# A change to a kernel

A Trainium2 kernel in Tile for eight cores. Each change is traced through the code before it is run; then its result is given, and at the end why.

## The inputs

From the reference program:

~~~python
kernel_name = 'mk_xattn_ffn_d1_seqx_r8_136057'
~~~

The reference program's inputs, by name, type and shape, before any split over the cores:

~~~text
x: bfloat16 [16, 128, 256]
ctx_1024: bfloat16 [16, 128, 128]
fside_BxSx2_0: bfloat16 [16, 128, 2]
L0_xattn_Wq: bfloat16 [256, 256]
L0_xattn_Wkv: bfloat16 [128, 512]
L0_xattn_Wout: bfloat16 [256, 256]
L0_xattn_bout: bfloat16 [256]
L0_ffn_W1: bfloat16 [1024, 256]
L0_ffn_b1: bfloat16 [1024]
L0_ffn_W2: bfloat16 [256, 1024]
L0_ffn_b2: bfloat16 [256]
L0_ffn_s_act1: bfloat16 [1]
L0_ffn_s_act2: bfloat16 [1]
~~~

## The kernel

This version passes the check below.

~~~python
import math
import concourse.bass as bass
from concourse import mybir
F32 = mybir.dt.float32
BF16 = mybir.dt.bfloat16
I32 = mybir.dt.int32
ALU = mybir.AluOpType
ACTF = mybir.ActivationFunctionType
AX = mybir.AxisListType
MAGIC = 1.5 * 2.0**23
NB = 2
CORES = ("core_a", "core_b", "hbm")
GROUPS = [list(range(8))]
SCALE = 1.0 / math.sqrt(8.0)
DEN_LO, DEN_HI = 1e-15, 1e15
def input_shard_spec():
    return {
        "x": (CORES, None, None),
        "ctx_1024": (CORES, None, None),
        "fside_BxSx2_0": (CORES, None, None),
        "L0_ffn_W1": (CORES, None),
        "L0_ffn_W2": (None, CORES),
    }
def kernel(tc, ins, outs):
    nc = tc.nc
    x, ctx, pos = ins["x"], ins["ctx_1024"], ins["fside_BxSx2_0"]
    Wq, Wkv, Wout, bout = (ins["L0_xattn_" + k] for k in ("Wq", "Wkv", "Wout", "bout"))
    W1, b1, W2, b2 = (ins["L0_ffn_" + k] for k in ("W1", "b1", "W2", "b2"))
    s1, s2 = ins["L0_ffn_s_act1"], ins["L0_ffn_s_act2"]
    out = outs[0]
    v, act, pool, pe = nc.vector, nc.scalar, nc.gpsimd, nc.tensor
    with (
        tc.tile_pool(name="sb", bufs=1) as sb,
        tc.tile_pool(name="work", bufs=2) as wk,
        tc.tile_pool(name="psl", bufs=2, space=bass.MemoryType.PSUM) as psl,
        tc.tile_pool(name="psm", bufs=2, space=bass.MemoryType.PSUM) as psm,
        tc.tile_pool(name="pso", bufs=1, space=bass.MemoryType.PSUM) as pso,
    ):
        def T(shape, dt, name):
            return sb.tile(shape, dt, name=name)
        def mm_ps(shape, dt, name):
            return psm.tile(shape, dt, name=name, tag="mm")
        x_sb = T([128, NB, 256], BF16, "x_sb")
        ctx_sb = T([128, NB, 128], BF16, "ctx_sb")
        pos_sb = T([128, NB, 2], BF16, "pos_sb")
        wq_sb = T([128, 2, 256], BF16, "wq_sb")
        wkv_sb = T([128, 512], BF16, "wkv_sb")
        wo_sb = T([128, 2, 256], BF16, "wo_sb")
        w12 = T([128, 2, 256], BF16, "w12")
        b1_sb = T([8, 128], BF16, "b1_sb")
        b2_sb = T([128, 256], BF16, "b2_sb")
        bo_sb = T([1, 256], BF16, "bo_sb")
        ss = T([128, 2], BF16, "ss")
        ident = T([128, 128], BF16, "ident")
        m16 = T([128, 4, 4], BF16, "m16")
        m4 = T([128, 4], BF16, "m4")
        mask = T([128, 4, 128], BF16, "mask")
        neg192 = T([128, 256], BF16, "neg192")
        neg128 = T([128, 128], BF16, "neg128")
        ones_row = T([2, 128], BF16, "ones_row")
        c128 = T([128, 1], F32, "c128")
        c192 = T([128, 1], F32, "c192")
        magic = T([128, 2], F32, "magic")
        mhalf = T([128, 1], F32, "mhalf")
        s24 = T([24, 3, 8], BF16, "s24")
        s8 = T([24, 8], BF16, "s8")
        sel = T([24, 8, 128], BF16, "sel")
        vaug = T([128, NB, 32, 9], BF16, "vaug")
        avt = pso.tile([128, 512], F32, name="avt")
        xb = pso.tile([128, 512], F32, name="xb")
        av = avt[:, 0:288].rearrange("p (h e) -> p h e", e=9)
        def constants():
            v.memset(neg192[:], -192.0)
            v.memset(neg128[:], -128.0)
            pool.memset(ident[:], 1.0)
            pool.affine_select(out=ident[:], in_=ident[:], pattern=[[-1, 128]], base=0,
                               channel_multiplier=1, compare_op=ALU.is_equal, fill=0.0)
            v.memset(m16[:], 1.0)
            pool.affine_select(out=m16[:], in_=m16[:], pattern=[[-32, 4], [-8, 4]], base=0,
                               channel_multiplier=1, compare_op=ALU.is_ge, fill=0.0)
            pool.affine_select(out=m16[:], in_=m16[:], pattern=[[32, 4], [8, 4]], base=7,
                               channel_multiplier=-1, compare_op=ALU.is_ge, fill=0.0)
            v.memset(ones_row[:], 1.0)
            v.memset(c128[:], 128.0)
            v.memset(c192[:], 192.0)
            v.memset(magic[:, 0:1], MAGIC)
            v.memset(magic[:, 1:2], -MAGIC)
            v.memset(mhalf[:], -0.5)
            v.memset(vaug[:, :, :, 8:9], 1.0)
            v.memset(s24[:], 1.0)
            pool.affine_select(out=s24[:], in_=s24[:], pattern=[[-8, 3], [-1, 8]], base=0,
                               channel_multiplier=1, compare_op=ALU.is_equal, fill=0.0)
            v.tensor_reduce(out=m4[:], in_=m16[:].rearrange("p g j -> p j g"), axis=AX.X, op=ALU.max)
            pool.tensor_copy(mask[:], m4[:].unsqueeze(2).to_broadcast([128, 4, 128]))
            v.tensor_reduce(out=s8[:], in_=s24[:].rearrange("p i t -> p t i"), axis=AX.X, op=ALU.max)
            v.tensor_copy(sel[:], s8[:].unsqueeze(2).to_broadcast([24, 8, 128]))
        def warm(n, cols=224):
            for _ in range(n):
                pe.matmul(avt[:, 288:288 + cols], lhsT=neg128[:], rhs=neg192[:, 0:cols], start=True, stop=True)
        ang = T([128, NB, 2, 2, 2, 2], F32, "ang")
        angk = T([128, NB, 2, 8], F32, "angk")
        sck = T([128, NB, 2, 16, 8], BF16, "sck")
        scq = T([128, NB, 2, 16, 8], BF16, "scq")
        def angles():
            pos_bc = pos_sb[:].unsqueeze(3).to_broadcast([128, NB, 2, 2])
            for c in range(2):
                for f in range(2):
                    v.tensor_scalar(out=ang[:, :, c, :, f], in0=pos_bc, scalar1=(1.0, 0.01)[f] / (2 * math.pi),
                                    scalar2=(0.25, 0.0)[c], op0=ALU.mult, op1=ALU.add)
            angv = ang[:].rearrange("n b c p f s -> n b c (p f s)")
            v.tensor_scalar(out=angk[:], in0=angv, scalar1=MAGIC, scalar2=-MAGIC, op0=ALU.add, op1=ALU.add)
            v.tensor_tensor(out=angk[:], in0=angv, in1=angk[:], op=ALU.subtract)
            for b in range(NB):
                act.activation(sck[:, b], angk[:, b].unsqueeze(2).to_broadcast([128, 2, 16, 8]), ACTF.Sin, scale=2 * math.pi)
        def scale_tables(eng, b):
            eng.tensor_scalar(out=scq[:, b], in0=sck[:, b], scalar1=rstd[:, b:b + 1], scalar2=None, op0=ALU.mult)
        xn = T([128, NB, 256], BF16, "xn")
        mv = T([128, NB, 2], F32, "mv")
        rstd = T([128, NB], F32, "rstd")
        sts = T([128, NB, 6], F32, "sts")
        def ln1_aggr(b):
            v.bn_aggr(mv[:, b], sts[:, b])
        def ln1_rstd(b):
            v.tensor_scalar(out=rstd[:, b:b + 1], in0=mv[:, b, 1:2], scalar1=1e-5, scalar2=None, op0=ALU.add)
            pool.tensor_tensor(out=rstd[:, b:b + 1], in0=rstd[:, b:b + 1], in1=mhalf[:], op=ALU.pow)
        def ln1(b):
            ln1_aggr(b)
            ln1_rstd(b)
        def center(eng, b):
            eng.tensor_scalar(out=xn[:, b], in0=x_sb[:, b], scalar1=mv[:, b, 0:1], scalar2=None, op0=ALU.subtract)
        tabs = T([128, NB, 2, 2, 128], BF16, "tabs")
        xT = T([128, NB, 2, 128], BF16, "xT")
        cT = T([128, NB, 128], BF16, "cT")
        kblk = T([128, NB, 2, 4, 128], BF16, "kblk")
        qprod = T([128, NB, 2, 2, 128], BF16, "qprod")
        kprod = T([128, NB, 2, 2, 128], BF16, "kprod")
        kr = T([128, NB, 2, 128], BF16, "kr")
        wks = T([128, 256], BF16, "wks")
        wqs = T([128, 512], BF16, "wqs")
        wq_flat = wq_sb[:].rearrange("p k m -> p (k m)")
        def swap(eng, dst, src, s):
            d = dst.rearrange("p (m s) -> p m s", s=2)[:, :, s:s + 1]
            o = src.rearrange("p (m s) -> p m s", s=2)[:, :, 1 - s:2 - s]
            if s == 0:
                eng.tensor_scalar(out=d, in0=o, scalar1=-1.0, scalar2=None, op0=ALU.mult)
            else:
                eng.tensor_copy(d, o)
        def tables(b, which):
            tps = mm_ps([128, len(which), 2, 128], BF16, f"tabps{b}{which[0]}")
            for n, i in enumerate(which):
                for c in range(2):
                    pe.transpose(tps[:, n, c], (scq, sck)[i][:, b, c].rearrange("n r d -> n (r d)"), ident[:])
            return tps
        def k_tables():
            tps = mm_ps([128, NB, 2, 128], BF16, "ktabps")
            for b in range(NB):
                for c in range(2):
                    pe.transpose(tps[:, b, c], sck[:, b, c].rearrange("n r d -> n (r d)"), ident[:])
            return tps
        def x_transpose(b):
            xtp = mm_ps([128, 2, 128], BF16, f"xtp{b}")
            for k in range(2):
                pe.transpose(xtp[:, k], xn[:, b, k * 128:(k + 1) * 128], ident[:])
            return xtp
        def k_proj(ps, b, t):
            for s in range(2):
                pe.matmul(ps[:, s], lhsT=(wkv_sb, wks)[s][:, t * 128:(t + 1) * 128], rhs=cT[:, b], start=True, stop=True)
        def q_proj(ps, b, t):
            for s in range(2):
                for k in range(2):
                    w = wq_flat if s == 0 else wqs[:]
                    pe.matmul(ps[:, s], lhsT=w[:, k * 256 + t * 128:k * 256 + (t + 1) * 128], rhs=xT[:, b, k],
                              start=(k == 0), stop=(k == 1))
        def rot(dst, ps, b, i, t):
            v.tensor_tensor(out=dst[:, b, t], in0=ps, in1=tabs[:, b, i], op=ALU.mult)
        def rot2(dst, ps, b, i):
            v.tensor_tensor(out=dst[:, b], in0=ps, in1=tabs[:, b, i].unsqueeze(1).to_broadcast([128, 2, 2, 128]), op=ALU.mult)
        qr = T([128, NB, 2, 128], BF16, "qr")
        def q_add(b, t0, t1):
            v.tensor_tensor(out=qr[:, b, t0:t1], in0=qprod[:, b, t0:t1, 0], in1=qprod[:, b, t0:t1, 1], op=ALU.add)
        def k_add(b, t0, t1):
            v.tensor_tensor(out=kr[:, b, t0:t1], in0=kprod[:, b, t0:t1, 0], in1=kprod[:, b, t0:t1, 1], op=ALU.add)
        def k_mask(eng, b, t0, t1):
            n = t1 - t0
            eng.tensor_tensor(out=kblk[:, b, t0:t1], in0=kr[:, b, t0:t1].unsqueeze(2).to_broadcast([128, n, 4, 128]),
                              in1=mask[:].unsqueeze(1).to_broadcast([128, n, 4, 128]), op=ALU.mult)
        def v_proj(b):
            vps = mm_ps([128, 256], F32, f"vps{b}")
            pe.matmul(vps[:], lhsT=cT[:, b], rhs=wkv_sb[:, 256:512], start=True, stop=True)
            return vps
        def v_copy(eng, b, vps):
            (eng.tensor_copy if eng is v else eng.copy)(vaug[:, b, :, 0:8], vps[:].rearrange("n (h e) -> n h e", e=8))
        mx = T([128, 2], BF16, "mx")
        mxall = T([128, 8, 2], BF16, "mxall")
        wpay = T([128, 512], BF16, "wpay")
        w1a = T([128, 8, 256], BF16, "w1a")
        w2a = T([128, 8, 256], BF16, "w2a")
        sf = T([128, 2], F32, "sf")
        rsf = T([128, 2], F32, "rsf")
        s1sq = T([128, 2], F32, "s1sq")
        sw = T([128, 2], F32, "sw")
        inv = T([128, 2], F32, "inv")
        sc = T([128, 2], F32, "sc")
        isc = T([128, 2], F32, "isc")
        cc = T([128, 1], F32, "cc")
        b2f = T([128, 256], F32, "b2f")
        b1i = T([128, 8], F32, "b1i")
        b1p = T([128, 3, 8], BF16, "b1p")
        b1T = T([24, 128], BF16, "b1T")
        def bcast(dst, src, stream):
            with tc.collective(replica_groups=GROUPS, shared_outs=[dst], sems=1, stream=stream) as c:
                (recv,) = c.sems
                c.remote_dma_broadcast_einops(dst, src, remote_sem=recv, repeat="R p f -> S p R f")
                c.wait_inc(recv, 16, acquire=[dst])
        def absmax():
            v.tensor_reduce(out=mx[:], in_=w12[:], axis=AX.X, op=ALU.max, apply_absolute_value=True)
            bcast(mxall[:], mx[:], "mx")
        def scales_pre():
            pool.tensor_copy(sf[:], ss[:])
            pool.tensor_tensor(out=s1sq[:, 0:1], in0=sf[:, 0:1], in1=sf[:, 0:1], op=ALU.mult)
            pool.tensor_scalar(out=s1sq[:, 1:2], in0=s1sq[:, 0:1], scalar1=1e-5, scalar2=None, op0=ALU.mult)
        def scales_pre2():
            v.reciprocal(rsf[:], sf[:])
        wi = T([128, 2, 256], BF16, "wi")
        mx2 = T([128, 2], BF16, "mx2")
        m1 = T([2, 1], F32, "m1")
        md = T([2, 2], BF16, "md")
        def scale_a():
            v.tensor_reduce(out=mx2[:], in_=mxall[:].rearrange("p r w -> p w r"), axis=AX.X, op=ALU.max)
            mt = mm_ps([2, 128], BF16, "mt")
            pe.transpose(mt[:], mx2[:], ident[:])
            return mt
        def scale_b(mt):
            v.tensor_reduce(out=m1[:], in_=mt[:], axis=AX.X, op=ALU.max)
            v.tensor_scalar(out=md[:], in0=ident[0:2, 0:2], scalar1=m1[:], scalar2=None, op0=ALU.mult)
            mbc = mm_ps([128, 2], F32, "mbc")
            pe.matmul(mbc[:], lhsT=ones_row[:], rhs=md[:], start=True, stop=True)
            return mbc
        def scale_c(mbc):
            v.tensor_scalar(out=sw[:], in0=mbc[:], scalar1=1.0 / 7.0, scalar2=None, op0=ALU.mult)
            v.reciprocal(inv[:], sw[:])
        def quant():
            for i in range(2):
                v.tensor_scalar(out=wi[:, i], in0=w12[:, i], scalar1=inv[:, i:i + 1], scalar2=192.0, op0=ALU.mult, op1=ALU.add)
        def w_transpose():
            wps = mm_ps([128, 4, 128], BF16, "wps")
            for i in range(2):
                for k in range(2):
                    pe.transpose(wps[:, 2 * i + k], wi[:, i, k * 128:(k + 1) * 128], ident[:])
            return wps
        def send_w(wps, between):
            v.tensor_scalar(out=wpay[:], in0=wps[:].rearrange("p i f -> p (i f)"), scalar1=-192.0, scalar2=None, op0=ALU.add)
            with tc.collective(replica_groups=GROUPS, shared_outs=[w1a[:], w2a[:]], sems=2, stream="w") as c:
                r1, r2 = c.sems
                c.remote_dma_broadcast_einops(w1a[:], wpay[:, 0:256], remote_sem=r1, repeat="R p f -> S p R f")
                c.remote_dma_broadcast_einops(w2a[:], wpay[:, 256:512], remote_sem=r2, repeat="R p f -> S p R f")
                between()
                c.wait_inc(r1, 16, acquire=[w1a[:]])
                c.wait_inc(r2, 16, acquire=[w2a[:]])
        def scales_post():
            v.tensor_tensor(out=sc[:], in0=sf[:], in1=sw[:], op=ALU.mult)
            v.tensor_tensor(out=cc[:], in0=sc[:, 0:1], in1=rsf[:, 1:2], op=ALU.mult)
            v.reciprocal(isc[:], sc[:])
        def b1_transpose():
            b1t = mm_ps([128, 8], BF16, "b1t")
            pe.transpose(b1t[:], b1_sb[:], ident[0:8, 0:8])
            v.tensor_copy(b1i[:], b1t[:])
        def b1_steps(eng):
            def int1():
                eng.tensor_scalar(out=b1i[:], in0=b1i[:], scalar1=isc[:, 0:1], scalar2=2.0**31, op0=ALU.mult, op1=ALU.min)
            def int2():
                eng.tensor_scalar(out=b1i[:], in0=b1i[:], scalar1=-(2.0**31), scalar2=MAGIC, op0=ALU.max, op1=ALU.add)
            def int3():
                eng.tensor_scalar(out=b1i[:], in0=b1i[:], scalar1=-MAGIC, scalar2=None, op0=ALU.add)
            def part(i):
                return lambda: eng.tensor_copy(b1p[:, i], b1i[:])
            def rest(i):
                return lambda: eng.tensor_tensor(out=b1i[:], in0=b1i[:], in1=b1p[:, i], op=ALU.subtract)
            return [int1, int2, int3, part(0), rest(0), part(1), rest(1), part(2)]
        def b1_rows():
            ps = mm_ps([24, 128], BF16, "b1Tp")
            pe.transpose(ps[:], b1p[:].rearrange("p i t -> p (i t)"), ident[:])
            v.tensor_copy(b1T[:], ps[:])
        def b2_int():
            act.activation(b2f[:], b2_sb[:], ACTF.Identity, scale=isc[:, 1:2], bias=magic[:, 0:1])
            act.activation(b2f[:], b2f[:], ACTF.Identity, bias=magic[:, 1:2])
        def b2_clip():
            v.tensor_scalar(out=b2f[:], in0=b2f[:], scalar1=2.0**31, scalar2=-(2.0**31), op0=ALU.min, op1=ALU.max)
        every = [T([128, 8, 258], BF16, f"every{b}") for b in range(NB)]
        at = T([128, NB, 32, 8], BF16, "at")
        rden = T([128, NB, 32], F32, "rden")
        atT = T([128, NB, 2, 128], BF16, "atT")
        wTs = [T([128, 8, 128], BF16, f"wT{i}") for i in range(4)]
        def norm_r(b, lo, hi):
            v.reciprocal(rden[:, b, lo:hi], av[:, lo:hi, 8])
        def norm_m(b, lo, hi):
            v.tensor_tensor(out=at[:, b, lo:hi], in0=av[:, lo:hi, 0:8],
                            in1=rden[:, b, lo:hi].unsqueeze(2).to_broadcast([128, hi - lo, 8]), op=ALU.mult)
        def norm(b, lo, hi):
            norm_r(b, lo, hi)
            norm_m(b, lo, hi)
        def at_transpose(b, t):
            ps = mm_ps([128, 128], BF16, "atT_ps")
            pe.transpose(ps[:], at[:, b, 16 * t:16 * t + 16].rearrange("p h e -> p (h e)"), ident[:])
            return ps
        def at_copy(b, t, ps):
            v.tensor_copy(atT[:, b, t], ps[:])
        split_q = {(0, 0), (0, 1)}
        def logits(b, gg):
            lg = psl.tile([128, 2, 4, 128], F32, name="lg", tag="lg")
            for j in range(4):
                for g2 in range(2):
                    g = gg * 2 + g2
                    t, r = g // 4, g % 4
                    terms = [qprod[32 * r:32 * r + 32, b, t, s] for s in range(2)] if (b, t) in split_q else [qr[32 * r:32 * r + 32, b, t]]
                    for n, rhs in enumerate(terms):
                        pe.matmul(lg[:, g2, j], lhsT=kblk[32 * r:32 * r + 32, b, t, j], rhs=rhs,
                                  start=(n == 0), stop=(n == len(terms) - 1))
            return lg
        def expw(b, gg, lg):
            act.activation(wTs[gg][:], lg[:].rearrange("p a j q -> p (a j) q"), ACTF.Exp, scale=SCALE)
        def av_mm(b, gg):
            for h8 in range(8):
                h = gg * 8 + h8
                pe.matmul(av[:, h], lhsT=wTs[gg][:, h8], rhs=vaug[:, b, h], start=True, stop=True)
        def attn_safe(b):
            for g in range(8):
                t, r = g // 4, g % 4
                lg = psl.tile([128, 4, 128], F32, name="lgs", tag="lg")
                terms = [qprod[32 * r:32 * r + 32, b, t, s] for s in range(2)] if (b, t) in split_q else [qr[32 * r:32 * r + 32, b, t]]
                for n, lhsT in enumerate(terms):
                    pe.matmul(lg[:], lhsT=lhsT, rhs=kblk[32 * r:32 * r + 32, b, t], start=(n == 0), stop=(n == len(terms) - 1))
                mrow = wk.tile([128, 4], F32, name="mrow")
                v.tensor_reduce(out=mrow[:], in_=lg[:], axis=AX.X, op=ALU.max)
                ls = wk.tile([128, 4, 128], F32, name="ls")
                v.tensor_tensor(out=ls[:], in0=lg[:], in1=mrow[:].unsqueeze(2).to_broadcast([128, 4, 128]), op=ALU.subtract)
                wr = wk.tile([128, 4, 128], BF16, name="wr")
                act.activation(wr[:], ls[:], ACTF.Exp, scale=SCALE)
                wtp = mm_ps([128, 4, 128], BF16, "wtp")
                for j in range(4):
                    pe.transpose(wtp[:, j], wr[:, j], ident[:])
                wT = wk.tile([128, 4, 128], BF16, name="wTs")
                v.tensor_copy(wT[:], wtp[:])
                for j in range(4):
                    h = g * 4 + j
                    pe.matmul(av[:, h], lhsT=wT[:, j], rhs=vaug[:, b, h], start=True, stop=True)
            norm(b, 0, 32)
            for t in range(2):
                at_copy(b, t, at_transpose(b, t))
        class S:
            pass
        def flag(b):
            q = S()
            q.hq = {}
            q.mine = wk.tile([128, 258], BF16, name="mine")
            rc = wk.tile([128, 32], F32, name="rc")
            v.memset(q.mine[:, 257:258], 0.0)
            pool.tensor_scalar(out=rc[:], in0=rden[:, b], scalar1=1.0 / DEN_HI, scalar2=1.0 / DEN_LO, op0=ALU.max, op1=ALU.min)
            pool.tensor_tensor(out=rc[:], in0=rc[:], in1=rden[:, b], op=ALU.subtract)
            q.rc = rc
            return q
        def flag2(q):
            v.tensor_reduce(out=q.mine[:, 256:257], in_=q.rc[:], axis=AX.X, op=ALU.max, apply_absolute_value=True)
        def out_proj_a(q, b):
            q.x2p = xb[:, 256 * b:256 * b + 256]
            pe.matmul(q.x2p, lhsT=ident[:], rhs=x_sb[:, b], start=True, stop=False)
            pe.matmul(q.x2p, lhsT=ones_row[0:1], rhs=bo_sb[:], start=False, stop=False)
            pe.matmul(q.x2p, lhsT=atT[:, b, 0], rhs=wo_sb[:, 0], start=False, stop=False)
        def out_proj_b(q, b):
            pe.matmul(q.x2p, lhsT=atT[:, b, 1], rhs=wo_sb[:, 1], start=False, stop=True)
        def ln2_st(q):
            q.st = wk.tile([128, 6], F32, name="st")
            v.bn_stats(q.st[:], q.x2p)
        def ln2_ag(q):
            q.mv2 = wk.tile([128, 2], F32, name="mv2")
            v.bn_aggr(q.mv2[:], q.st[:])
        def ln2_stats(q, b):
            ln2_st(q)
            ln2_ag(q)
        def ln2_rs_pool_a(q):
            q.rs = wk.tile([128, 1], F32, name="rs")
            v.tensor_scalar(out=q.rs[:], in0=q.mv2[:, 1:2], scalar1=s1sq[:, 0:1], scalar2=s1sq[:, 1:2], op0=ALU.mult, op1=ALU.add)
        def ln2_rs_pool_b(q):
            pool.tensor_tensor(out=q.rs[:], in0=q.rs[:], in1=mhalf[:], op=ALU.pow)
        def ln2_rs(q):
            mv2 = q.mv2
            rs = q.rs = wk.tile([128, 1], F32, name="rs")
            act.activation(rs[:], mv2[:, 1:2], ACTF.Ln, scale=s1sq[:, 0:1], bias=s1sq[:, 1:2])
            act.activation(rs[:], rs[:], ACTF.Exp, scale=-0.5)
        def ln2_nmean(q):
            q.nm = wk.tile([128, 1], F32, name="nm")
            v.tensor_scalar(out=q.nm[:], in0=q.mv2[:, 0:1], scalar1=-1.0, scalar2=None, op0=ALU.mult)
        def ln2_nb(q):
            q.nb = wk.tile([128, 1], F32, name="nb")
            v.tensor_scalar(out=q.nb[:], in0=q.nm[:], scalar1=q.rs[:], scalar2=c192[:], op0=ALU.mult, op1=ALU.add)
        def ln2_quant(q, eng):
            q.xq = wk.tile([128, 256], BF16, name="xq")
            if eng is act:
                act.activation(q.xq[:], q.x2p, ACTF.Identity, scale=q.rs[:], bias=q.nb[:])
            else:
                v.tensor_scalar(out=q.xq[:], in0=q.x2p, scalar1=q.rs[:], scalar2=q.nb[:], op0=ALU.mult, op1=ALU.add)
        def resid(q):
            q.x2b = wk.tile([128, 256], F32, name="x2b")
            v.scalar_tensor_tensor(out=q.x2b[:], in0=b2f[:], scalar=sc[:, 1:2], in1=q.x2p, op0=ALU.mult, op1=ALU.add)
        def hp_bias(q):
            q.hp = psl.tile([128, 2, 4, 128], F32, name="hp", tag="lg")
            for hh in range(2):
                pe.matmul(q.hp[:, hh], lhsT=b1T[:], rhs=sel[:, 4 * hh:4 * hh + 4], start=True, stop=False)
        def xq_transpose(q):
            ps = mm_ps([128, 2, 128], F32, "xqT_ps")
            pe.matmul(ps[:], lhsT=ones_row[0:1], rhs=neg192[0:1, 0:256], start=True, stop=False)
            for k in range(2):
                pe.matmul(ps[:, k], lhsT=q.xq[:, k * 128:(k + 1) * 128], rhs=ident[:], start=False, stop=(k == 1))
            q.xqps = ps
        def xq_clip(q):
            q.xqT = wk.tile([128, 2, 128], BF16, name="xqT")
            v.tensor_scalar(out=q.xqT[:], in0=q.xqps[:], scalar1=-8.0, scalar2=7.0, op0=ALU.max, op1=ALU.min)
        def ffn1(q, hh):
            hp = q.hp[:, hh]
            for t4 in range(4):
                for k in range(2):
                    pe.matmul(hp[:, t4], lhsT=w1a[:, 4 * hh + t4, k * 128:(k + 1) * 128], rhs=q.xqT[:, k], start=False,
                              stop=(t4 == 3 and k == 1))
        def evac(q, hh, eng):
            hp = q.hp[:, hh]
            hq = q.hq[hh] = wk.tile([128, 4, 128], BF16, name=f"hq{hh}")
            if eng is act:
                act.activation(hq[:], hp, ACTF.Identity, scale=cc[:], bias=c128[:])
            else:
                v.tensor_scalar(out=hq[:], in0=hp, scalar1=cc[:], scalar2=128.0, op0=ALU.mult, op1=ALU.add)
        def clip(q, hh):
            if hh == 0:
                q.hc = wk.tile([128, 8, 128], BF16, name="hc")
            v.tensor_scalar(out=q.hc[:, 4 * hh:4 * hh + 4], in0=q.hq[hh][:], scalar1=128.0, scalar2=143.0, op0=ALU.max, op1=ALU.min)
        def ffn2_pre(q):
            q.op = mm_ps([128, 256], F32, "op")
            for t in range(8):
                pe.matmul(q.op[:], lhsT=neg128[:], rhs=w2a[:, t], start=(t == 0), stop=False)
        def ffn2(q, hh):
            for t in range(4 * hh, 4 * hh + 4):
                pe.matmul(q.op[:], lhsT=q.hc[:, t], rhs=w2a[:, t], start=False, stop=(t == 7))
        def send(q, b):
            v.scalar_tensor_tensor(out=q.mine[:, 0:256], in0=q.op[:], scalar=sc[:, 1:2], in1=q.x2b[:], op0=ALU.mult, op1=ALU.add)
            bcast(every[b][:], q.mine[:], f"b{b}")
            nc.sync.dma_start(out=out.rearrange("(r b) n d -> n r b d", b=NB)[:, :, b], in_=every[b][:, :, 0:256])
        def finish(b):
            q = flag(b)
            flag2(q)
            out_proj_a(q, b)
            out_proj_b(q, b)
            ln2_stats(q, b)
            ln2_nmean(q)
            ln2_rs(q)
            ln2_nb(q)
            resid(q)
            ln2_quant(q, act)
            hp_bias(q)
            xq_transpose(q)
            xq_clip(q)
            ffn2_pre(q)
            for hh in range(2):
                ffn1(q, hh)
                evac(q, hh, act)
                clip(q, hh)
            for hh in range(2):
                ffn2(q, hh)
            send(q, b)
        with tc.manual_schedule():
            nc.sync.dma_start(out=pos_sb[:], in_=pos.rearrange("b n d -> n b d"))
            nc.sync.dma_start(out=x_sb[:], in_=x.rearrange("b n d -> n b d"))
            nc.sync.dma_start(out=ctx_sb[:], in_=ctx.rearrange("b n d -> n b d"))
            nc.sync.dma_start(out=wkv_sb[:], in_=Wkv[:, :])
            nc.sync.dma_start(out=wq_sb[:], in_=Wq.rearrange("(k p) m -> p k m", p=128))
            nc.sync.dma_start(out=w12[:, 0], in_=W1[:, :])
            nc.sync.dma_start(out=w12[:, 1].rearrange("p (r f) -> p r f", r=2), in_=W2.rearrange("(r p) f -> p r f", p=128))
            nc.sync.dma_start(out=ss[:, 0:1], in_=s1[:].partition_broadcast(128))
            nc.sync.dma_start(out=ss[:, 1:2], in_=s2[:].partition_broadcast(128))
            nc.sync.dma_start(out=wo_sb[:], in_=Wout.rearrange("(k p) m -> p k m", p=128))
            nc.sync.dma_start(out=bo_sb[:], in_=bout[:].unsqueeze(0))
            nc.sync.dma_start(out=b1_sb[:], in_=b1[:].rearrange("(t p) -> t p", t=8))
            nc.sync.dma_start(out=b2_sb[:], in_=b2[:].partition_broadcast(128))
            constants()
            warm(14)
            angles()
            v.bn_stats(sts[:, 0], x_sb[:, 0])
            ln1(0)
            center(v, 0)
            ctp = mm_ps([128, NB, 128], BF16, "ctp")
            for b in range(NB):
                pe.transpose(ctp[:, b], ctx_sb[:, b], ident[:])
            act.copy(cT[:], ctp[:])
            tk = k_tables()
            act.copy(tabs[:, :, 1], tk[:])
            swap(v, wks[:], wkv_sb[:, 0:256], 0)
            swap(v, wks[:], wkv_sb[:, 0:256], 1)
            xtp = x_transpose(0)
            act.copy(xT[:, 0], xtp[:])
            act.preload_act_table_set("natural_log_exp_and_others")
            swap(v, wqs[:], wq_flat, 0)
            swap(pool, wqs[:], wq_flat, 1)
            k0a = mm_ps([128, 2, 128], F32, "k0a")
            k_proj(k0a, 0, 0)
            warm(1)
            scale_tables(v, 0)
            tq0 = tables(0, [0])
            qps0 = psl.tile([128, 2, 128], F32, name="qps0", tag="lg")
            q_proj(qps0, 0, 0)
            rot(kprod, k0a[:], 0, 1, 0)
            v.tensor_copy(tabs[:, 0, 0], tq0[:, 0])
            k_add(0, 0, 1)
            rot(qprod, qps0[:], 0, 0, 0)
            k_mask(v, 0, 0, 1)
            k0b = mm_ps([128, 2, 128], F32, "k0b")
            k_proj(k0b, 0, 1)
            xbv = [xb[:, 256 * t:256 * t + 256].rearrange("p (s q) -> p s q", s=2) for t in range(2)]
            q_proj(xbv[0], 0, 1)
            vps = v_proj(0)
            v_copy(act, 0, vps)
            scales_pre()
            v.bn_stats(sts[:, 1], x_sb[:, 1])
            rot(kprod, k0b[:], 0, 1, 1)
            warm(6)
            lg0 = logits(0, 0)
            expw(0, 0, lg0)
            ln1_aggr(1)
            rot(qprod, xbv[0], 0, 0, 1)
            center(v, 1)
            k_add(0, 1, 2)
            ln1_rstd(1)
            k_mask(v, 0, 1, 2)
            lg1 = logits(0, 1)
            expw(0, 1, lg1)
            k_proj(xbv[1], 1, 0)
            k1b = mm_ps([128, 2, 128], F32, "k1b")
            k_proj(k1b, 1, 1)
            xtp = x_transpose(1)
            v.tensor_copy(xT[:, 1], xtp[:])
            warm(2)
            av_mm(0, 0)
            lg2 = logits(0, 2)
            expw(0, 2, lg2)
            rot(kprod, xbv[1], 1, 1, 0)
            rot(kprod, k1b[:], 1, 1, 1)
            scale_tables(v, 1)
            k_add(1, 0, 2)
            q_proj(xbv[0], 1, 0)
            q_proj(xbv[1], 1, 1)
            tq1 = tables(1, [0])
            lg3 = logits(0, 3)
            expw(0, 3, lg3)
            k_mask(pool, 1, 1, 2)
            v.tensor_copy(tabs[:, 1, 0], tq1[:, 0])
            rot(qprod, xbv[0], 1, 0, 0)
            rot(qprod, xbv[1], 1, 0, 1)
            q_add(1, 0, 2)
            k_mask(v, 1, 0, 1)
            av_mm(0, 1)
            vps = v_proj(1)
            warm(2)
            av_mm(0, 2)
            lg4 = logits(1, 0)
            expw(1, 0, lg4)
            absmax()
            norm_r(0, 0, 16)
            norm_m(0, 0, 16)
            v_copy(v, 1, vps)
            av_mm(0, 3)
            lg5 = logits(1, 1)
            expw(1, 1, lg5)
            norm_r(0, 16, 32)
            a0 = at_transpose(0, 0)
            at_copy(0, 0, a0)
            norm_m(0, 16, 32)
            warm(1)
            av_mm(1, 0)
            q0 = flag(0)
            lg6 = logits(1, 2)
            expw(1, 2, lg6)
            scales_pre2()
            mt = scale_a()
            mbc = scale_b(mt)
            scale_c(mbc)
            quant()
            a1 = at_transpose(0, 1)
            at_copy(0, 1, a1)
            wps = w_transpose()
            warm(2)
            av_mm(1, 1)
            norm_r(1, 0, 16)
            send_w(wps, lambda: None)
            norm_m(1, 0, 16)
            lg7 = logits(1, 3)
            expw(1, 3, lg7)
            out_proj_a(q0, 0)
            out_proj_b(q0, 0)
            a0 = at_transpose(1, 0)
            at_copy(1, 0, a0)
            scales_post()
            ln2_st(q0)
            b1_transpose()
            b1s = b1_steps(v)
            b1s[0]()
            ln2_ag(q0)
            b1s[1]()
            ln2_nmean(q0)
            warm(2)
            av_mm(1, 2)
            norm_r(1, 16, 24)
            b1s[2]()
            norm_m(1, 16, 24)
            b1s[3]()
            b1s[4]()
            warm(3)
            av_mm(1, 3)
            norm_r(1, 24, 32)
            b1s[5]()
            norm_m(1, 24, 32)
            b1s[6]()
            a1 = at_transpose(1, 1)
            at_copy(1, 1, a1)
            b1s[7]()
            q1 = flag(1)
            out_proj_a(q1, 1)
            out_proj_b(q1, 1)
            ln2_rs(q0)
            ln2_nb(q0)
            ln2_quant(q0, act)
            ln2_st(q1)
            ln2_ag(q1)
            ln2_nmean(q1)
            ln2_rs(q1)
            b1_rows()
            xq_transpose(q0)
            xq_clip(q0)
            hp_bias(q0)
            ln2_nb(q1)
            ln2_quant(q1, act)
            ffn1(q0, 0)
            evac(q0, 0, act)
            xq_transpose(q1)
            xq_clip(q1)
            hp_bias(q1)
            ffn1(q0, 1)
            evac(q0, 1, v)
            ffn1(q1, 0)
            evac(q1, 0, act)
            clip(q0, 0)
            b2_int()
            clip(q0, 1)
            ffn1(q1, 1)
            evac(q1, 1, v)
            b2_clip()
            resid(q0)
            ffn2_pre(q0)
            ffn2(q0, 0)
            ffn2(q0, 1)
            flag2(q0)
            send(q0, 0)
            clip(q1, 0)
            clip(q1, 1)
            resid(q1)
            flag2(q1)
            ffn2_pre(q1)
            ffn2(q1, 0)
            ffn2(q1, 1)
            send(q1, 1)
        fl = T([128, 8], BF16, "fl")
        v.tensor_tensor(out=fl[:], in0=every[0][:, :, 256], in1=every[1][:, :, 256], op=ALU.max)
        fb = T([128, 1], BF16, "fb")
        v.tensor_scalar(out=fl[:], in0=fl[:], scalar1=0.0, scalar2=None, op0=ALU.not_equal)
        v.tensor_reduce(out=fb[:], in_=fl[:], axis=AX.X, op=ALU.max)
        ftp = mm_ps([1, 128], BF16, "ftp")
        pe.transpose(ftp[:], fb[:], ident[:])
        fi = T([1, 1], I32, "fi")
        v.tensor_reduce(out=fi[:], in_=ftp[:], axis=AX.X, op=ALU.max)
        rv = nc.values_load(fi[:], min_val=0, max_val=1)
        with tc.If(rv > 0):
            for b in range(NB):
                attn_safe(b)
                finish(b)
~~~

## The check

Each version is built for the chip and then run in the instruction-level simulator with its race detector on. The run must end, and the outputs must be finite and agree with the reference within bounds. A version can fail by a data race, a semaphore race, a deadlock, NaN or inf, wrong values, a read of memory that it has not written, or a refusal by the build. The simulator fills memory that was never written with NaN and refuses most reads of bytes that still belong to an earlier tile. Tile gives a tile its slot at its first write; tiles of one tag take their slots in the order in which the code first writes them, while other ready work may be reordered; a deadlock over slots is found when the kernel is built.

## Change 1, to the kernel above

~~~diff
--- before.py
+++ after.py
@@ -33,13 +33,12 @@
         tc.tile_pool(name="sb", bufs=1) as sb,
         tc.tile_pool(name="work", bufs=2) as wk,
         tc.tile_pool(name="psl", bufs=2, space=bass.MemoryType.PSUM) as psl,
-        tc.tile_pool(name="psm", bufs=2, space=bass.MemoryType.PSUM) as psm,
-        tc.tile_pool(name="pso", bufs=1, space=bass.MemoryType.PSUM) as pso,
+        tc.tile_pool(name="psm", bufs=1, space=bass.MemoryType.PSUM) as psm,
     ):
         def T(shape, dt, name):
             return sb.tile(shape, dt, name=name)
-        def mm_ps(shape, dt, name):
-            return psm.tile(shape, dt, name=name, tag="mm")
+        def mm_ps(shape, dt, name, bank="M"):
+            return psm.tile(shape, dt, name=name, tag="bank" + bank)
         x_sb = T([128, NB, 256], BF16, "x_sb")
         ctx_sb = T([128, NB, 128], BF16, "ctx_sb")
         pos_sb = T([128, NB, 2], BF16, "pos_sb")
@@ -66,9 +65,9 @@
         s8 = T([24, 8], BF16, "s8")
         sel = T([24, 8, 128], BF16, "sel")
         vaug = T([128, NB, 32, 9], BF16, "vaug")
-        avt = pso.tile([128, 512], F32, name="avt")
-        xb = pso.tile([128, 512], F32, name="xb")
-        av = avt[:, 0:288].rearrange("p (h e) -> p h e", e=9)
+        avs = {}
+        def av_bank(b, bank):
+            avs[b] = mm_ps([128, 32, 9], F32, f"av{b}", bank)
         def constants():
             v.memset(neg192[:], -192.0)
             v.memset(neg128[:], -128.0)
@@ -94,9 +93,9 @@
             pool.tensor_copy(mask[:], m4[:].unsqueeze(2).to_broadcast([128, 4, 128]))
             v.tensor_reduce(out=s8[:], in_=s24[:].rearrange("p i t -> p t i"), axis=AX.X, op=ALU.max)
             v.tensor_copy(sel[:], s8[:].unsqueeze(2).to_broadcast([24, 8, 128]))
-        def warm(n, cols=224):
+        def warm(n, dst):
             for _ in range(n):
-                pe.matmul(avt[:, 288:288 + cols], lhsT=neg128[:], rhs=neg192[:, 0:cols], start=True, stop=True)
+                pe.matmul(dst, lhsT=neg128[:], rhs=neg192[:], start=True, stop=True)
         ang = T([128, NB, 2, 2, 2, 2], F32, "ang")
         angk = T([128, NB, 2, 8], F32, "angk")
         sck = T([128, NB, 2, 16, 8], BF16, "sck")
@@ -145,20 +144,20 @@
                 eng.tensor_scalar(out=d, in0=o, scalar1=-1.0, scalar2=None, op0=ALU.mult)
             else:
                 eng.tensor_copy(d, o)
-        def tables(b, which):
-            tps = mm_ps([128, len(which), 2, 128], BF16, f"tabps{b}{which[0]}")
+        def tables(b, which, bank="M"):
+            tps = mm_ps([128, len(which), 2, 128], BF16, f"tabps{b}{which[0]}", bank)
             for n, i in enumerate(which):
                 for c in range(2):
                     pe.transpose(tps[:, n, c], (scq, sck)[i][:, b, c].rearrange("n r d -> n (r d)"), ident[:])
             return tps
-        def k_tables():
-            tps = mm_ps([128, NB, 2, 128], BF16, "ktabps")
+        def k_tables(bank):
+            tps = mm_ps([128, NB, 2, 128], BF16, "ktabps", bank)
             for b in range(NB):
                 for c in range(2):
                     pe.transpose(tps[:, b, c], sck[:, b, c].rearrange("n r d -> n (r d)"), ident[:])
             return tps
-        def x_transpose(b):
-            xtp = mm_ps([128, 2, 128], BF16, f"xtp{b}")
+        def x_transpose(b, bank="M"):
+            xtp = mm_ps([128, 2, 128], BF16, f"xtp{b}", bank)
             for k in range(2):
                 pe.transpose(xtp[:, k], xn[:, b, k * 128:(k + 1) * 128], ident[:])
             return xtp
@@ -184,8 +183,8 @@
             n = t1 - t0
             eng.tensor_tensor(out=kblk[:, b, t0:t1], in0=kr[:, b, t0:t1].unsqueeze(2).to_broadcast([128, n, 4, 128]),
                               in1=mask[:].unsqueeze(1).to_broadcast([128, n, 4, 128]), op=ALU.mult)
-        def v_proj(b):
-            vps = mm_ps([128, 256], F32, f"vps{b}")
+        def v_proj(b, bank="M"):
+            vps = mm_ps([128, 256], F32, f"vps{b}", bank)
             pe.matmul(vps[:], lhsT=cT[:, b], rhs=wkv_sb[:, 256:512], start=True, stop=True)
             return vps
         def v_copy(eng, b, vps):
@@ -242,8 +241,8 @@
         def quant():
             for i in range(2):
                 v.tensor_scalar(out=wi[:, i], in0=w12[:, i], scalar1=inv[:, i:i + 1], scalar2=192.0, op0=ALU.mult, op1=ALU.add)
-        def w_transpose():
-            wps = mm_ps([128, 4, 128], BF16, "wps")
+        def w_transpose(bank="X"):
+            wps = mm_ps([128, 4, 128], BF16, "wps", bank)
             for i in range(2):
                 for k in range(2):
                     pe.transpose(wps[:, 2 * i + k], wi[:, i, k * 128:(k + 1) * 128], ident[:])
@@ -292,9 +291,9 @@
         atT = T([128, NB, 2, 128], BF16, "atT")
         wTs = [T([128, 8, 128], BF16, f"wT{i}") for i in range(4)]
         def norm_r(b, lo, hi):
-            v.reciprocal(rden[:, b, lo:hi], av[:, lo:hi, 8])
+            v.reciprocal(rden[:, b, lo:hi], avs[b][:, lo:hi, 8])
         def norm_m(b, lo, hi):
-            v.tensor_tensor(out=at[:, b, lo:hi], in0=av[:, lo:hi, 0:8],
+            v.tensor_tensor(out=at[:, b, lo:hi], in0=avs[b][:, lo:hi, 0:8],
                             in1=rden[:, b, lo:hi].unsqueeze(2).to_broadcast([128, hi - lo, 8]), op=ALU.mult)
         def norm(b, lo, hi):
             norm_r(b, lo, hi)
@@ -303,11 +302,19 @@
             ps = mm_ps([128, 128], BF16, "atT_ps")
             pe.transpose(ps[:], at[:, b, 16 * t:16 * t + 16].rearrange("p h e -> p (h e)"), ident[:])
             return ps
+        def at_transpose2(b):
+            ps = mm_ps([128, 2, 128], BF16, "atT2_ps")
+            for t in range(2):
+                pe.transpose(ps[:, t], at[:, b, 16 * t:16 * t + 16].rearrange("p h e -> p (h e)"), ident[:])
+            return ps
+        def at_copy2(b, ps):
+            v.tensor_copy(atT[:, b], ps[:])
         def at_copy(b, t, ps):
             v.tensor_copy(atT[:, b, t], ps[:])
         split_q = {(0, 0), (0, 1)}
-        def logits(b, gg):
+        def logits(b, gg, nwarm=0):
             lg = psl.tile([128, 2, 4, 128], F32, name="lg", tag="lg")
+            warm(nwarm, lg[:, 0, 0:2])
             for j in range(4):
                 for g2 in range(2):
                     g = gg * 2 + g2
@@ -322,8 +329,9 @@
         def av_mm(b, gg):
             for h8 in range(8):
                 h = gg * 8 + h8
-                pe.matmul(av[:, h], lhsT=wTs[gg][:, h8], rhs=vaug[:, b, h], start=True, stop=True)
+                pe.matmul(avs[b][:, h], lhsT=wTs[gg][:, h8], rhs=vaug[:, b, h], start=True, stop=True)
         def attn_safe(b):
+            av_bank(b, "P")
             for g in range(8):
                 t, r = g // 4, g % 4
                 lg = psl.tile([128, 4, 128], F32, name="lgs", tag="lg")
@@ -343,7 +351,7 @@
                 v.tensor_copy(wT[:], wtp[:])
                 for j in range(4):
                     h = g * 4 + j
-                    pe.matmul(av[:, h], lhsT=wT[:, j], rhs=vaug[:, b, h], start=True, stop=True)
+                    pe.matmul(avs[b][:, h], lhsT=wT[:, j], rhs=vaug[:, b, h], start=True, stop=True)
             norm(b, 0, 32)
             for t in range(2):
                 at_copy(b, t, at_transpose(b, t))
@@ -361,8 +369,8 @@
             return q
         def flag2(q):
             v.tensor_reduce(out=q.mine[:, 256:257], in_=q.rc[:], axis=AX.X, op=ALU.max, apply_absolute_value=True)
-        def out_proj_a(q, b):
-            q.x2p = xb[:, 256 * b:256 * b + 256]
+        def out_proj_a(q, b, bank="X"):
+            q.x2p = mm_ps([128, 256], F32, f"x2p{b}", bank)[:]
             pe.matmul(q.x2p, lhsT=ident[:], rhs=x_sb[:, b], start=True, stop=False)
             pe.matmul(q.x2p, lhsT=ones_row[0:1], rhs=bo_sb[:], start=False, stop=False)
             pe.matmul(q.x2p, lhsT=atT[:, b, 0], rhs=wo_sb[:, 0], start=False, stop=False)
@@ -402,12 +410,13 @@
         def resid(q):
             q.x2b = wk.tile([128, 256], F32, name="x2b")
             v.scalar_tensor_tensor(out=q.x2b[:], in0=b2f[:], scalar=sc[:, 1:2], in1=q.x2p, op0=ALU.mult, op1=ALU.add)
-        def hp_bias(q):
+        def hp_bias(q, nwarm=0):
             q.hp = psl.tile([128, 2, 4, 128], F32, name="hp", tag="lg")
+            warm(nwarm, q.hp[:, 0, 0:2])
             for hh in range(2):
                 pe.matmul(q.hp[:, hh], lhsT=b1T[:], rhs=sel[:, 4 * hh:4 * hh + 4], start=True, stop=False)
-        def xq_transpose(q):
-            ps = mm_ps([128, 2, 128], F32, "xqT_ps")
+        def xq_transpose(q, bank="M"):
+            ps = mm_ps([128, 2, 128], F32, "xqT_ps", bank)
             pe.matmul(ps[:], lhsT=ones_row[0:1], rhs=neg192[0:1, 0:256], start=True, stop=False)
             for k in range(2):
                 pe.matmul(ps[:, k], lhsT=q.xq[:, k * 128:(k + 1) * 128], rhs=ident[:], start=False, stop=(k == 1))
@@ -432,8 +441,8 @@
             if hh == 0:
                 q.hc = wk.tile([128, 8, 128], BF16, name="hc")
             v.tensor_scalar(out=q.hc[:, 4 * hh:4 * hh + 4], in0=q.hq[hh][:], scalar1=128.0, scalar2=143.0, op0=ALU.max, op1=ALU.min)
-        def ffn2_pre(q):
-            q.op = mm_ps([128, 256], F32, "op")
+        def ffn2_pre(q, bank="Q"):
+            q.op = mm_ps([128, 256], F32, "op", bank)
             for t in range(8):
                 pe.matmul(q.op[:], lhsT=neg128[:], rhs=w2a[:, t], start=(t == 0), stop=False)
         def ffn2(q, hh):
@@ -480,7 +489,8 @@
             nc.sync.dma_start(out=b1_sb[:], in_=b1[:].rearrange("(t p) -> t p", t=8))
             nc.sync.dma_start(out=b2_sb[:], in_=b2[:].partition_broadcast(128))
             constants()
-            warm(14)
+            w0 = psl.tile([128, 256], F32, name="w0", tag="lg")
+            warm(11, w0[:])
             angles()
             v.bn_stats(sts[:, 0], x_sb[:, 0])
             ln1(0)
@@ -489,181 +499,177 @@
             for b in range(NB):
                 pe.transpose(ctp[:, b], ctx_sb[:, b], ident[:])
             act.copy(cT[:], ctp[:])
-            tk = k_tables()
+            tk = k_tables("X")
             act.copy(tabs[:, :, 1], tk[:])
             swap(v, wks[:], wkv_sb[:, 0:256], 0)
             swap(v, wks[:], wkv_sb[:, 0:256], 1)
-            xtp = x_transpose(0)
+            xtp = x_transpose(0, "P")
             act.copy(xT[:, 0], xtp[:])
             act.preload_act_table_set("natural_log_exp_and_others")
             swap(v, wqs[:], wq_flat, 0)
             swap(pool, wqs[:], wq_flat, 1)
-            k0a = mm_ps([128, 2, 128], F32, "k0a")
+            k0a = mm_ps([128, 2, 128], F32, "k0a", "Q")
             k_proj(k0a, 0, 0)
-            warm(1)
             scale_tables(v, 0)
+            warm(1, w0[:])
             tq0 = tables(0, [0])
-            qps0 = psl.tile([128, 2, 128], F32, name="qps0", tag="lg")
-            q_proj(qps0, 0, 0)
+            q0a = psl.tile([128, 2, 128], F32, name="q0a", tag="lg")
+            q_proj(q0a, 0, 0)
+            k0b = mm_ps([128, 2, 128], F32, "k0b", "X")
+            k_proj(k0b, 0, 1)
+            q0b = mm_ps([128, 2, 128], F32, "q0b", "P")
+            q_proj(q0b, 0, 1)
             rot(kprod, k0a[:], 0, 1, 0)
             v.tensor_copy(tabs[:, 0, 0], tq0[:, 0])
             k_add(0, 0, 1)
-            rot(qprod, qps0[:], 0, 0, 0)
+            rot(qprod, q0a[:], 0, 0, 0)
             k_mask(v, 0, 0, 1)
-            k0b = mm_ps([128, 2, 128], F32, "k0b")
-            k_proj(k0b, 0, 1)
-            xbv = [xb[:, 256 * t:256 * t + 256].rearrange("p (s q) -> p s q", s=2) for t in range(2)]
-            q_proj(xbv[0], 0, 1)
             vps = v_proj(0)
+            k1a = mm_ps([128, 2, 128], F32, "k1a", "Q")
+            k_proj(k1a, 1, 0)
             v_copy(act, 0, vps)
+            raw = {}
+            for nm, ps in (("k0b", k0b), ("q0b", q0b), ("k1a", k1a)):
+                raw[nm] = T([128, 2, 128], BF16, "raw_" + nm)
+                act.copy(raw[nm][:], ps[:])
             scales_pre()
             v.bn_stats(sts[:, 1], x_sb[:, 1])
-            rot(kprod, k0b[:], 0, 1, 1)
-            warm(6)
-            lg0 = logits(0, 0)
+            absmax()
+            lg0 = logits(0, 0, 4)
             expw(0, 0, lg0)
             ln1_aggr(1)
-            rot(qprod, xbv[0], 0, 0, 1)
+            rot(kprod, raw["k0b"][:], 0, 1, 1)
+            rot(qprod, raw["q0b"][:], 0, 0, 1)
+            ln1_rstd(1)
             center(v, 1)
             k_add(0, 1, 2)
-            ln1_rstd(1)
             k_mask(v, 0, 1, 2)
-            lg1 = logits(0, 1)
+            lg1 = logits(0, 1, 3)
             expw(0, 1, lg1)
-            k_proj(xbv[1], 1, 0)
-            k1b = mm_ps([128, 2, 128], F32, "k1b")
+            k1b = mm_ps([128, 2, 128], F32, "k1b", "X")
             k_proj(k1b, 1, 1)
             xtp = x_transpose(1)
             v.tensor_copy(xT[:, 1], xtp[:])
-            warm(2)
+            av_bank(0, "P")
             av_mm(0, 0)
             lg2 = logits(0, 2)
             expw(0, 2, lg2)
-            rot(kprod, xbv[1], 1, 1, 0)
+            rot(kprod, raw["k1a"][:], 1, 1, 0)
+            scale_tables(v, 1)
             rot(kprod, k1b[:], 1, 1, 1)
-            scale_tables(v, 1)
+            tq1 = tables(1, [0])
+            q1 = mm_ps([128, 2, 2, 128], F32, "q1", "Q")
+            q_proj(q1[:, 0], 1, 0)
+            q_proj(q1[:, 1], 1, 1)
+            v.tensor_copy(tabs[:, 1, 0], tq1[:, 0])
             k_add(1, 0, 2)
-            q_proj(xbv[0], 1, 0)
-            q_proj(xbv[1], 1, 1)
-            tq1 = tables(1, [0])
             lg3 = logits(0, 3)
             expw(0, 3, lg3)
             k_mask(pool, 1, 1, 2)
-            v.tensor_copy(tabs[:, 1, 0], tq1[:, 0])
-            rot(qprod, xbv[0], 1, 0, 0)
-            rot(qprod, xbv[1], 1, 0, 1)
-            q_add(1, 0, 2)
+            vps = v_proj(1, "X")
+            rot(qprod, q1[:, 0], 1, 0, 0)
             k_mask(v, 1, 0, 1)
+            q_add(1, 0, 1)
             av_mm(0, 1)
-            vps = v_proj(1)
-            warm(2)
             av_mm(0, 2)
-            lg4 = logits(1, 0)
+            lg4 = logits(1, 0, 2)
             expw(1, 0, lg4)
-            absmax()
-            norm_r(0, 0, 16)
-            norm_m(0, 0, 16)
+            mt = scale_a()
             v_copy(v, 1, vps)
+            mbc = scale_b(mt)
+            rot(qprod, q1[:, 1], 1, 0, 1)
             av_mm(0, 3)
-            lg5 = logits(1, 1)
+            scale_c(mbc)
+            scales_pre2()
+            quant()
+            q_add(1, 1, 2)
+            lg5 = logits(1, 1, 2)
             expw(1, 1, lg5)
-            norm_r(0, 16, 32)
-            a0 = at_transpose(0, 0)
-            at_copy(0, 0, a0)
-            norm_m(0, 16, 32)
-            warm(1)
+            norm_r(0, 0, 32)
+            wps = w_transpose()
+            norm_m(0, 0, 32)
+            av_bank(1, "Q")
             av_mm(1, 0)
             q0 = flag(0)
-            lg6 = logits(1, 2)
+            send_w(wps, lambda: None)
+            lg6 = logits(1, 2, 2)
             expw(1, 2, lg6)
-            scales_pre2()
-            mt = scale_a()
-            mbc = scale_b(mt)
-            scale_c(mbc)
-            quant()
-            a1 = at_transpose(0, 1)
-            at_copy(0, 1, a1)
-            wps = w_transpose()
-            warm(2)
+            a0 = at_transpose2(0)
+            at_copy2(0, a0)
+            scales_post()
+            out_proj_a(q0, 0, "P")
+            out_proj_b(q0, 0)
             av_mm(1, 1)
-            norm_r(1, 0, 16)
-            send_w(wps, lambda: None)
-            norm_m(1, 0, 16)
-            lg7 = logits(1, 3)
-            expw(1, 3, lg7)
-            out_proj_a(q0, 0)
-            out_proj_b(q0, 0)
-            a0 = at_transpose(1, 0)
-            at_copy(1, 0, a0)
-            scales_post()
-            ln2_st(q0)
             b1_transpose()
             b1s = b1_steps(v)
             b1s[0]()
+            ln2_st(q0)
+            b1s[1]()
+            lg7 = logits(1, 3, 2)
+            expw(1, 3, lg7)
             ln2_ag(q0)
-            b1s[1]()
+            b1s[2]()
             ln2_nmean(q0)
-            warm(2)
             av_mm(1, 2)
-            norm_r(1, 16, 24)
-            b1s[2]()
-            norm_m(1, 16, 24)
+            norm_r(1, 0, 24)
             b1s[3]()
+            norm_m(1, 0, 24)
             b1s[4]()
-            warm(3)
+            a0 = at_transpose(1, 0)
+            at_copy(1, 0, a0)
+            q1_ = flag(1)
+            out_proj_a(q1_, 1, "X")
             av_mm(1, 3)
             norm_r(1, 24, 32)
             b1s[5]()
             norm_m(1, 24, 32)
             b1s[6]()
             a1 = at_transpose(1, 1)
+            b1s[7]()
             at_copy(1, 1, a1)
-            b1s[7]()
-            q1 = flag(1)
-            out_proj_a(q1, 1)
-            out_proj_b(q1, 1)
+            out_proj_b(q1_, 1)
             ln2_rs(q0)
             ln2_nb(q0)
             ln2_quant(q0, act)
-            ln2_st(q1)
-            ln2_ag(q1)
-            ln2_nmean(q1)
-            ln2_rs(q1)
+            ln2_st(q1_)
+            ln2_ag(q1_)
+            ln2_rs(q1_)
+            ln2_nmean(q1_)
             b1_rows()
             xq_transpose(q0)
             xq_clip(q0)
-            hp_bias(q0)
-            ln2_nb(q1)
-            ln2_quant(q1, act)
+            hp_bias(q0, 4)
             ffn1(q0, 0)
             evac(q0, 0, act)
-            xq_transpose(q1)
-            xq_clip(q1)
-            hp_bias(q1)
+            ln2_nb(q1_)
+            ln2_quant(q1_, act)
+            xq_transpose(q1_, "Q")
+            xq_clip(q1_)
             ffn1(q0, 1)
             evac(q0, 1, v)
-            ffn1(q1, 0)
-            evac(q1, 0, act)
+            hp_bias(q1_)
+            ffn1(q1_, 0)
+            evac(q1_, 0, act)
             clip(q0, 0)
+            clip(q0, 1)
+            ffn1(q1_, 1)
+            evac(q1_, 1, v)
             b2_int()
-            clip(q0, 1)
-            ffn1(q1, 1)
-            evac(q1, 1, v)
             b2_clip()
             resid(q0)
-            ffn2_pre(q0)
+            flag2(q0)
+            ffn2_pre(q0, "M")
             ffn2(q0, 0)
             ffn2(q0, 1)
-            flag2(q0)
             send(q0, 0)
-            clip(q1, 0)
-            clip(q1, 1)
-            resid(q1)
-            flag2(q1)
-            ffn2_pre(q1)
-            ffn2(q1, 0)
-            ffn2(q1, 1)
-            send(q1, 1)
+            clip(q1_, 0)
+            clip(q1_, 1)
+            resid(q1_)
+            flag2(q1_)
+            ffn2_pre(q1_, "Q")
+            ffn2(q1_, 0)
+            ffn2(q1_, 1)
+            send(q1_, 1)
         fl = T([128, 8], BF16, "fl")
         v.tensor_tensor(out=fl[:], in0=every[0][:, :, 256], in1=every[1][:, :, 256], op=ALU.max)
         fb = T([128, 1], BF16, "fb")
~~~

### Trace

1. The diff, in order.
- Pools: `psm` goes to bufs=1, `pso` goes away, and `mm_ps` takes a bank name, giving tags bankM, bankX, bankP, bankQ.
- `avt`, `xb`, `av` become per-batch tiles `avs[b]` of [128,32,9] F32.
- `warm` takes a destination; `logits` and `hp_bias` can warm into their own tile.
- `tables`, `k_tables`, `x_transpose`, `v_proj`, `w_transpose`, `out_proj_a`, `xq_transpose`, `ffn2_pre` take a bank.
- `at_transpose2` and `at_copy2` are new; `attn_safe` calls `av_bank(b, "P")`.
- Main schedule: tile `w0`, `q0a`, `q0b`, `k1a`, `q1`, and three BF16 copies `raw`; `absmax`, scale, quant and send moved up; batch 1 state renamed `q1_`; `flag(1)`, `b2_int`, `flag2` moved.

2. Does PSUM fit? `lg` is 2·4·128·4 = 4096 bytes, two banks, with bufs=2: four banks. Each bank tag holds at most 2 KiB (`q1`: 2·2·128·4 = 2048). Four tags at bufs=1 give four banks. The total is eight, the whole of PSUM.

3. Can bufs=1 deadlock? A tag can block if a tile is first written before an earlier tile's last read in program order.
- Bank M: `ctp`, `tq0`, `vps`(0), `xtp`(1), `tq1`, `mt`, `mbc`, `atT2_ps`, `b1t`, two `atT_ps`, `b1Tp`, `xqT_ps`(0), `op`(0), then `ftp`. `tq0` is read by `v.tensor_copy(tabs[:, 0, 0], ...)` before `v_proj(0)`. `mt` is reduced into `m1` before `mbc` is written. `op`(0) is read in `send(q0, 0)`.
- Bank X: `ktabps`, `k0b`, `k1b`, `vps`(1), `wps`, `x2p1`. `k0b` is copied to raw before `k1b`; `rot(kprod, k1b...)` precedes `v_proj(1, "X")`; `v_copy(v, 1, vps)` precedes `w_transpose`; `send_w` reads `wps` before `out_proj_a(q1_, 1, "X")`.
- Bank P: `xtp0`, `q0b`, `av0`, `x2p0`. `norm_m(0, 0, 32)` is the last read of `av0` and precedes `out_proj_a(q0, 0, "P")`.
- Bank Q: `k0a`, `k1a`, `q1`, `av1`, `xqT_ps`(1), `op`(1). `rot(kprod, k0a...)` precedes `k_proj(k1a...)`; the second `rot` of `q1` precedes `av_mm(1, 0)`; `norm_m(1, 24, 32)` precedes `xq_transpose(q1_, "Q")`.
No cycle appears.

4. Tag `lg`, two slots: `w0`, `q0a`, `lg0`, `lg1`, and so on. The last write to `w0` is `warm(1, w0[:])`, before `lg0`; `rot(qprod, q0a...)` precedes `lg1`. Later, `lg6`, `lg7`, hp0, hp1 follow with their readers before them: `lg7` is read by `expw(1, 3, lg7)` before hp1. It closes.

5. Do warm matmuls disturb accumulation? `warm(nwarm, lg[:, 0, 0:2])` writes 256 columns of bank g2=0 before any logit. Each logit group begins with `start=(n == 0)`, and its terms follow one another before the next group opens. The Trainium skill's PSUM page says a first_mm overwrites its own outputs and clears bits only, so the warm values vanish. In `hp_bias` both bias matmuls start after the warm ones and cover all 512 columns. The operand shapes, [128,2,128] against [128,256], hold 256 columns each.

6. Is `x2p1` hurt by av work between `out_proj_a` and `out_proj_b`? `av_mm(1, 3)` writes bank Q while `x2p1` is in X. Its bits are not cleared.

7. Order of operands in the moved work. `scales_pre2` comes before `scales_post`, which needs `rsf`. `scale_c` yields `inv` before `quant`. `q_add(1, 0, 1)` precedes `lg4`, which uses t=0; `q_add(1, 1, 2)` precedes `lg6`, which uses t=1. `scale_tables(v, 1)` follows `ln1_rstd(1)`. The three raw tiles are written by `act.copy` before the `rot` reads. `wTs[0]` is rewritten by `expw(1, 0, ...)` after `av_mm(0, 0)`. These close; the raw tiles add 3·512 bytes, too little to matter.

8. Flags: who writes `rden` before `flag` reads it? `flag(b)` runs `pool.tensor_scalar(out=rc[:], in0=rden[:, b], ...)` and then a subtract with `in1=rden[:, b]`, over all 32 columns. For b=0, `norm_r(0, 0, 32)` precedes `q0 = flag(0)`: 32 of 32 columns written.

9. For b=1 the printed order is `norm_r(1, 0, 24)`, `norm_m(1, 0, 24)`, `at_transpose(1, 0)`, `at_copy(1, 0, a0)`, `q1_ = flag(1)`, `out_proj_a(q1_, 1, "X")`, `av_mm(1, 3)`, `norm_r(1, 24, 32)`. At `flag(1)` only columns 0 to 23 of `rden[:, 1]` exist. Columns 24 to 31 are written afterwards.

10. Could a dependency turn that order round? Tile takes dependencies from program order. The read precedes the write, so the edge is write-after-read: `norm_r(1, 24, 32)` waits for the pool instructions. The body is under `tc.manual_schedule()`. Before the change `flag(1)` stood after `norm_r(1, 24, 32)`, so the move took away the producer.

11. Could another writer have filled those bytes? `rden` is `T([128, NB, 32], F32, "rden")`, a bufs=1 tile of its own; only `norm_r` writes it. The fallback's `norm(b, 0, 32)` comes much later. No memset covers it. The columns hold the never-written fill, NaN, on every schedule.

12. What follows: max and min may drop the NaN, but the subtract takes `rden` again, so 8 columns of `rc` become NaN; `flag2(q1_)` reduces `rc` into `mine[:, 256:257]`. That column is not stored to `out`; it only steers the fallback, so final values could even be right. The read of never-written bytes comes first, at `flag(1)`.

13. Remaining places: `b2_int` moved but still before `b2_clip` and `resid(q0)`; `flag2(q0)` still precedes `send(q0, 0)`. In `finish`, x2p uses X, op uses Q, `xqT_ps` uses M, each read before reuse.

14. Weighing: banks, slots and accumulation close. The certain fault is `flag(1)` reading `rden[:, 1, 24:32]` ahead of `norm_r(1, 24, 32)`. The forecast is a failure by a read of unwritten memory, with NaN on the way as the alternative label; a pass would need the stray NaN to go unnoticed.

Verdict before the run: it reads memory that it has not written, or goes out of bounds (chance of passing: 6 in 100).

### Result

The version read memory that it had not written, or went out of bounds.

~~~text
concourse.bass_interp.WorkerFailure: Worker process crashed during simulation: 1 (exit code 1), 2 (exit code 1), 3 (exit code 1)
Worker 1 raised RuntimeError: Attempt to read data for sbuf tensor rden_174 (id: 74) accessed memory that's partially uninitialized
(The other workers' errors are in this exception's `raised`, and on stderr.)
~~~

## Trying a fix

Steps 8 to 12 of the trace found this fault. The message names `rden_174`, partially uninitialized: `flag(1)` reads all 32 columns while `norm_r(1, 0, 24)` has filled 24. The repair must read after `norm_r(1, 24, 32)`, yet leave `out_proj_a(q1_, 1, "X")` early.

~~~diff
--- before.py
+++ after.py
@@ -358,6 +358,6 @@
         class S:
             pass
-        def flag(b):
-            q = S()
+        def flag(b, q=None):
+            q = S() if q is None else q
             q.hq = {}
             q.mine = wk.tile([128, 258], BF16, name="mine")
@@ -618,8 +618,9 @@
             a0 = at_transpose(1, 0)
             at_copy(1, 0, a0)
-            q1_ = flag(1)
+            q1_ = S()
             out_proj_a(q1_, 1, "X")
             av_mm(1, 3)
             norm_r(1, 24, 32)
+            flag(1, q1_)
             b1s[5]()
             norm_m(1, 24, 32)
~~~

`norm_r(1, 24, 32)` now completes the 32 columns before both pool reads, and `out_proj_a` needs only an empty state object. `hq`, `mine` and `rc` are set before their first uses, and no tile is added. What remains is a fault that the early stop hid: the one-buffer banks, the earlier sends, or the extra BF16 rounding in `raw`. The bank order was traced without a conflict, so a pass is likely. Chance of passing: 88 in 100.

The patched version passed the check.

The pass confirms the cause and the patch, and bears out the forecast: no fault hidden by the early stop showed in the check, though the patched version was not run on a chip. The patch cures the fault: `flag(1, q1_)` reads only after all 32 reciprocals are written. The order it adds is the one the data needs. The early `out_proj_a(q1_, 1, "X")` stays, and `flag(0)` and the call in `finish` already follow their full ranges.

## Why change 1 failed

The rule comes from the task's check: a version can fail by a read of memory that it has not written, and here that read is refused. Tile takes dependencies in the order in which the code is traced, so a write traced after the read waits on it and cannot supply it. What protected `flag` before the change was only its place, after `norm_r(1, 24, 32)`.

The refusal is the simulator's. If a run went on past the read, it would test 8 heads of batch 1 on leftover bytes: the fallback for an out-of-range denominator could be missed, or taken without need.

The trace in hindsight. Steps 9 to 11 decided it and hold. Step 1 is inexact on one point: `xb` does not become `avs[b]`; its uses go to `q0b`, `k1a`, `q1` and the `x2p` tiles. The recounts hold: eight PSUM banks, 4096 bytes per `lg` slot, 2048 for `q1`, 512 bytes per raw tile. Step 12's NaN in `rc` was not observed, since the simulator stopped at the read. The pass of the patched version, which leaves banks, slots and warm-up matmuls as the change made them, bears out steps 2 to 6 under this check. No second fault showed.

To carry over. When a reschedule splits a producer into column ranges or moves its whole-range reader, as with `norm_r(1, 24, 32)` and `flag(1)`, count the columns written before the reader's new place. A helper that also creates an object needed early can drag such a read forward.
